# A change to a kernel

A Trainium2 kernel in raw Bass for eight cores. Each change is traced through the code before it is run; then its result is given, and at the end why.

## The inputs

From the reference program:

~~~python
kernel_name = 'mk_seq_postln_d1_jaxref_1024_0453b4'
def setup_inputs(seed: int = 0):
    np.random.seed(seed)
    _w = jnp.asarray
    def _L0_attn_setup():
        import jax, jax.numpy as jnp
        import numpy as np
        D_MODEL = 1024
        N_HEADS = 16
        D_LATENT = 256
        HEAD_DIM = D_MODEL // N_HEADS
        def apply_rope(x):
            B, T, H, D = x.shape
            inv_freq = 1.0 / 10000.0 ** (jnp.arange(0, D, 2, dtype=jnp.float32) / D)
            t = jnp.arange(T, dtype=jnp.float32)
            freqs = t[:, None] * inv_freq[None, :]
            sin_f = jnp.sin(freqs)[None, :, None, :]
            cos_f = jnp.cos(freqs)[None, :, None, :]
            x1, x2 = jnp.split(x, 2, axis=-1)
            return jnp.concatenate([x1 * cos_f - x2 * sin_f, x1 * sin_f + x2 * cos_f], axis=-1)
        key = jax.random.key(seed)
        ks = jax.random.split(key, 10)
        B, T = (4, 4096)
        s = lambda fan_in: 1.0 / np.sqrt(fan_in)
        return {'x': jax.random.normal(ks[0], (B, T, D_MODEL), dtype=jnp.float32), 'Wq': jax.random.normal(ks[1], (D_MODEL, D_MODEL), dtype=jnp.float32) * s(D_MODEL), 'bq': jnp.zeros((D_MODEL,), jnp.float32), 'Wdown': jax.random.normal(ks[2], (D_MODEL, D_LATENT), dtype=jnp.float32) * s(D_MODEL), 'bdown': jnp.zeros((D_LATENT,), jnp.float32), 'Wup': jax.random.normal(ks[3], (D_LATENT, 2 * D_MODEL), dtype=jnp.float32) * s(D_LATENT), 'bup': jnp.zeros((2 * D_MODEL,), jnp.float32), 'Wout': jax.random.normal(ks[4], (D_MODEL, D_MODEL), dtype=jnp.float32) * s(D_MODEL), 'bout': jnp.zeros((D_MODEL,), jnp.float32)}
    _L0_attn_in = _L0_attn_setup()
    def _L0_ffn_setup():
        import jax, jax.numpy as jnp
        import numpy as np
        DIM = 1024
        HIDDEN = 3072
        SCALE = 1.0 / 127.0
        def _dequant(w_int, dtype):
            return w_int.astype(dtype) * jnp.asarray(SCALE, dtype)
        key = jax.random.key(seed)
        k_x, k_g, k_u, k_d = jax.random.split(key, 4)
        x = jax.random.normal(k_x, (4, 2048, DIM), dtype=jnp.float32)
        w_gate = jax.random.randint(k_g, (HIDDEN, DIM), -127, 128, dtype=jnp.int32)
        w_up = jax.random.randint(k_u, (HIDDEN, DIM), -127, 128, dtype=jnp.int32)
        w_down = jax.random.randint(k_d, (DIM, HIDDEN), -127, 128, dtype=jnp.int32)
        return {'x': x, 'w_gate': w_gate, 'w_up': w_up, 'w_down': w_down}
    _L0_ffn_in = _L0_ffn_setup()
    _d = {
        "L0_attn_x": _L0_attn_in["x"],
        "L0_attn_Wq": _L0_attn_in["Wq"],
        "L0_attn_bq": _L0_attn_in["bq"],
        "L0_attn_Wdown": _L0_attn_in["Wdown"],
        "L0_attn_bdown": _L0_attn_in["bdown"],
        "L0_attn_Wup": _L0_attn_in["Wup"],
        "L0_attn_bup": _L0_attn_in["bup"],
        "L0_attn_Wout": _L0_attn_in["Wout"],
        "L0_attn_bout": _L0_attn_in["bout"],
        "L0_ffn_w_gate": _L0_ffn_in["w_gate"],
        "L0_ffn_w_up": _L0_ffn_in["w_up"],
        "L0_ffn_w_down": _L0_ffn_in["w_down"],
    }
    _x0 = _d["L0_attn_x"]
    _d["L0_attn_x"] = jax.random.normal(jax.random.fold_in(jax.random.key(seed), 1), (4, 8192, 1024), dtype=_x0.dtype)
    del _x0
    return _d
~~~

## The kernel

This version passes the check below. Parts that the changes do not touch are left out, as marked.

~~~python
import contextlib
import itertools
import numpy as np
import ml_dtypes
import concourse.bass as bass
import concourse.mybir as mybir
from concourse.bass_utils import run_bass_kernel_spmd
F32 = mybir.dt.float32
BF16 = mybir.dt.bfloat16
I32 = mybir.dt.int32
AF = mybir.ActivationFunctionType
ALU = mybir.AluOpType
AX = mybir.AxisListType
NCORES = 8
D = 1024
NH = 16
HD = 64
DL = 256
FF = 3072
TPC = 4096
ST = 512
NST = TPC // ST
NCH = TPC // 128
NB = 4
NM = FF // 128
EPS = 1e-5
SCL_FF = 1.0 / (127.0 * 127.0)
FIRST = ["L0", "L1"] + [f"K{j}" for j in range(8)] + [f"Q{j}" for j in range(8)]
VALUES = [f"V{m}{n}" for m in range(4) for n in range(2)]
PART = {
    (0, 0): ["L0", "L1", "V00"], (0, 1): ["Q0", "V01"],
# ... lines 32 to 35 left out
PART0 = {
    (0, 0): VALUES, (0, 1): [],
    (1, 0): ["L0", "L1"], (1, 1): ["V00", "V01", "V10", "V11", "Q0", "Q1"],
    (2, 0): ["V20", "V21", "V30", "V31", "Q2"], (2, 1): ["K0", "K1", "K2", "Q3"],
    (3, 0): ["Q4", "K3", "Q5"], (3, 1): ["K4", "K5", "Q6", "K6", "Q7", "K7"],
}
LEAD = 5
def on_act(s, u):
    return {"L": 1, "V": 0, "Q": 2, "K": 0 if s and u in ("K5", "K7") else 2}[u[0]]
def on_dve(s, u):
    return {"L": 0, "V": 1, "Q": 0, "K": 2 - on_act(s, u)}[u[0]]
def build_units():
    units = [(0, u) for u in FIRST]
    span = {}
    for s in range(1, NST):
        for c in range(4):
            for part in range(2):
                a = len(units)
                units += [(0 if s == 1 and c == 0 else s, u) for u in (PART0 if s == 1 else PART)[c, part]]
                span[s - 1, c, part] = (a, len(units))
    act = list(itertools.accumulate(on_act(s, u) for s, u in units))
    dve = list(itertools.accumulate(on_dve(s, u) for s, u in units))
    return units, span, act, dve
def build_nc():
    nc = bass.Bass("TRN2", target_bir_lowering=False)
    xt_d = nc.dram_tensor("xt", [NST, 128, 8 * ST], F32, kind="ExternalInput")
    xr_d = nc.dram_tensor("xr", [TPC, D], F32, kind="ExternalInput")
    wq_d = nc.dram_tensor("wq", [128, 8192], F32, kind="ExternalInput")
    wd_d = nc.dram_tensor("wd", [128, 2048], F32, kind="ExternalInput")
    wupk_d = nc.dram_tensor("wupk", [128, 2048], F32, kind="ExternalInput")
    wupv_d = nc.dram_tensor("wupv", [128, 2048], F32, kind="ExternalInput")
    wout_d = nc.dram_tensor("wout", [128, 8192], F32, kind="ExternalInput")
    wgu_d = nc.dram_tensor("wgu", [NM, 128, 2048], I32, kind="ExternalInput")
    wdn_d = nc.dram_tensor("wdn", [128, NM * 1024], I32, kind="ExternalInput")
    bias_d = nc.dram_tensor("bias", [128, 37], F32, kind="ExternalInput")
    bv_d = nc.dram_tensor("bv", [128, 1024], F32, kind="ExternalInput")
    bo_d = nc.dram_tensor("bo", [128, 1024], F32, kind="ExternalInput")
    odd_d = nc.dram_tensor("odd", [128, 16], I32, kind="ExternalInput")
    y_d = nc.dram_tensor("y", [TPC, D], F32, kind="ExternalOutput")
    v_s = [nc.dram_tensor(f"v_s{i}", [128, 4096], BF16) for i in range(2)]
    x1_s = nc.dram_tensor("x1_s", [TPC, D], BF16)
    wgu_s = nc.dram_tensor("wgu_s", [NM, 128, 2048], BF16)
    units, span, act_upto, dve_upto = build_units()
    NU = len(units)
    place = {(s, u): n for n, (s, u) in enumerate(units)}
    done = [max(place[s, u] for u in FIRST) for s in range(NST)]
# ... lines 82 to 84 left out
    late = contextlib.ExitStack()
    early = contextlib.ExitStack()
    stage = contextlib.ExitStack()
    with ctx:
        def sb(name, shape, dt, where=ctx):
            return where.enter_context(nc.sbuf_tensor(name, shape, dt))
        def sem(name):
            return ctx.enter_context(nc.semaphore(name))
        bias = sb("bias_sb", [128, 37], F32)
        bq, bk, bl, parity = bias[:, 0:16], bias[:, 16:32], bias[:, 32:34], bias[:, 34:36]
# ... lines 95 to 98 left out
        rstd = [sb(f"rstd{i}", [128, 1], F32) for i in range(2)]
        ve = [sb(f"ve{i}", [128, 1], F32) for i in range(2)]
        nmr = [sb(f"nmr{i}", [128, 1], F32) for i in range(2)]
        wgu = [sb(f"wgu{i}", [128, 2048], BF16) for i in range(4)]
        x1t0 = sb("x1t0", [128, 8 * 1024], BF16)
        sil = [sb(f"sil{i}", [128, 512], BF16) for i in range(4)]
        th = [sb(f"th{i}", [128, 512], F32) for i in range(2)]
        qh0 = sb("qh0", [128, 4096], BF16, late)
        kh0 = sb("kh0", [128, 4096], BF16, late)
        xt_f = sb("xt_f", [128, 4096], F32, stage)
        wd_f = sb("wd_f", [128, 2048], F32, stage)
        wupk_f = sb("wupk_f", [128, 2048], F32, stage)
        wq_f = sb("wq_f", [128, 8192], F32, stage)
        stage.close()
        wout = sb("wout_sb", [128, 8192], BF16, late)
        vg = [sb(f"vg{i}", [128, 4096], BF16, late) for i in range(2)]
        xb = [sb(f"xb{i}", [128, 1024], F32, late) for i in range(4)]
        qh = [qh0, sb("qh1", [128, 4096], BF16, late)]
        kh = [kh0, sb("kh1", [128, 4096], BF16, late)]
# ... lines 118 to 124 left out
        pt = [sb(f"pt{i}", [128, 512], BF16, late) for i in range(2)]
        zb = [sb(f"zb{i}", [128, 2048], BF16, late) for i in range(2)]
        ot = [sb(f"ot{i}", [128, 1024], BF16, late) for i in range(2)]
        x1b = [sb(f"x1b{i}", [128, 1024], BF16, late) for i in range(2)]
        bo = sb("bo_sb", [128, 1024], F32, late)
        wq = sb("wq_sb", [128, 8192], BF16, early)
        wd = sb("wd_sb", [128, 2048], BF16, early)
        wupk = sb("wupk_sb", [128, 2048], BF16, early)
        wupv = sb("wupv_sb", [128, 2048], BF16, early)
        bv = sb("bv_sb", [128, 1024], F32, early)
        xt = [sb(f"xt{i}", [128, 8 * ST], BF16, early) for i in range(2)]
        lat = sb("lat", [128, 2 * ST], BF16, early)
        vst = sb("vst", [128, 4096], BF16, early)
# ... lines 138 to 147 left out
        sp_ = ctx.enter_context(nc.psum_tensor("sp", [128, 2048], F32))
        pj = [ctx.enter_context(nc.psum_tensor(f"pj{i}", [128, 512], F32)) for i in range(4)]
        c_ld, bv_ld, bo_ld = sem("c_ld"), sem("bv_ld"), sem("bo_ld")
        xt0_ld = [sem(f"xt0_ld{c}") for c in range(8)]
        wd_ld, wk_ld = [sem(f"wd_ld{i}") for i in range(2)], [sem(f"wk_ld{i}") for i in range(2)]
        wq_ld = [sem(f"wq_ld{j}") for j in range(8)]
        wv_ld, wo_ld = sem("wv_ld"), sem("wo_ld")
        xt_ld = [sem(f"xt_ld{i}") for i in range(2)]
        xr_ld = [sem(f"xr_ld{i}") for i in range(4)]
        v_st, v_ld = sem("v_st"), [sem(f"v_ld{i}") for i in range(2)]
# ... lines 158 to 161 left out
        x1t_ld = [sem(f"x1t_ld{i}") for i in range(2)]
        x1r_ld = [sem(f"x1r_ld{i}") for i in range(3)]
        y_st = [sem(f"y_st{i}") for i in range(3)]
        dve_cast = sem("dve_cast")
        pe_ring, pe_s, pe_av, pe_o = sem("pe_ring"), sem("pe_s"), sem("pe_av"), sem("pe_o")
        act_ring, dve_ring = sem("act_ring"), sem("dve_ring")
        act_pk, dve_pk, dve_max, dve_sub = sem("act_pk"), sem("dve_pk"), sem("dve_max"), sem("dve_sub")
        act_exp, dve_sum, dve_rec, dve_wz = sem("act_exp"), sem("dve_sum"), sem("dve_rec"), sem("dve_wz")
        pool_pr, dve_pt, dve_z, act_ot = sem("pool_pr"), sem("dve_pt"), sem("dve_z"), sem("act_ot")
        pool_zero, pool_xb = sem("pool_zero"), sem("pool_xb")
# ... lines 172 to 174 left out
        dve_h, pe_dn, dve_r2, act_y = sem("dve_h"), sem("pe_dn"), sem("dve_r2"), sem("act_y")
        spg = sp_[:, :].rearrange("p (n c t) -> p n c t", n=16, t=2)
        def sync_prog(sp):
            sp.dma_start(wd_f[:, 0:1024], wd_d[:, 0:1024]).then_inc(wd_ld[0], 16)
            for c in range(8):
                sp.dma_start(xt_f[:, c * ST:(c + 1) * ST], xt_d[0, :, c * ST:(c + 1) * ST]).then_inc(xt0_ld[c], 16)
            sp.dma_start(wd_f[:, 1024:2048], wd_d[:, 1024:2048]).then_inc(wd_ld[1], 16)
            for i in range(2):
                sp.dma_start(wupk_f[:, 1024 * i:1024 * (i + 1)],
                             wupk_d[:, 1024 * i:1024 * (i + 1)]).then_inc(wk_ld[i], 16)
            for j in range(8):
                sp.dma_start(wq_f[:, j * 1024:(j + 1) * 1024], wq_d[:, j * 1024:(j + 1) * 1024]).then_inc(wq_ld[j], 16)
            def rows(j):
                sp.dma_start(xb[j % 4][:, :], xr_d[128 * j:128 * (j + 1), :]).then_inc(xr_ld[j % 4], 16)
            def values_out(s):
                sp.wait_ge(dve_ring, dve_upto[vdone[s]])
                sp.dma_start(v_s[s % 2][:, :], vst[:, :]).then_inc(v_st, 16)
            def values_in(s):
                sp.wait_ge(v_st, 16 * (s + 1))
                if s >= 2:
                    sp.wait_ge(pe_av, 8 * (s - 1))
                sp.dma_start(vg[s % 2][:, :].rearrange("p (i e) -> p i e", i=16),
                             bass.AP(v_s[s % 2], 0, [[256, 128], [32768, 16], [1, 256]])).then_inc(v_ld[s % 2], 16)
            def gate_up(n):
                sp.dma_start(wgu[n % 4][:, :], wgu_s[n % NM, :, :]).then_inc(wgu_ld[n % 4], 16)
            sp.wait_ge(dve_cast, 20)
            for j in range(4):
                rows(j)
            values_out(0)
            values_in(0)
            for k in range(NCH + 3):
                s, c = divmod(k, 4)
                if c == 3 and s + 1 < NST:
# ... lines 208 to 213 left out
                        x1_st[(k - 3) % 2], 16)
                    if k + 1 < NCH:
                        rows(k + 1)
                if k == 13:
                    sp.wait_ge(x1_st[0], 16 * 4)
                    sp.wait_ge(x1_st[1], 16 * 4)
                    x1_block(sp, 0)
# ... lines 221 to 251 left out
        def x1_block(sp, b):
            if b >= 2:
                sp.wait_ge(pe_gu, 4 * NM * (b - 1))
            for q in range(2):
                t0 = 1024 * b + 512 * q
                sp.dma_start_transpose(
                    x1t[b % 2][:, :].rearrange("p (c t) -> p c t", c=8)[:, :, 512 * q:512 * q + 512],
                    x1_s[t0:t0 + 512, :]).then_inc(x1t_ld[b % 2], 16)
        def y_store(sp, n):
            sp.wait_ge(act_y, n + 1)
            sp.dma_start(y_d[128 * n:128 * (n + 1), :], yb[n % 3][:, :]).then_inc(y_st[n % 3], 16)
        def gpsimd_prog(gp):
            gp.memset(zb[0][:, :], 0.0).then_inc(pool_zero, 1)
            gp.memset(zb[1][:, :], 0.0).then_inc(pool_zero, 1)
            gp.wait_ge(dve_cast, 17)
            gp.dma_start(wupv[:, :], wupv_d[:, :]).then_inc(wv_ld, 16)
            gp.dma_start(bv[:, :], bv_d[:, :]).then_inc(bv_ld, 16)
            gp.dma_start(xt[1][:, :], xt_d[1, :, :]).then_inc(xt_ld[1], 16)
            gp.dma_start(bo[:, :], bo_d[:, :]).then_inc(bo_ld, 16)
            gp.dma_start(wout[:, :], wout_d[:, :]).then_inc(wo_ld, 16)
            gp.wait_ge(c_ld, 32)
            def norm(j):
                gp.wait_ge(dve_mv, j + 1)
                if j >= 2:
                    if j - 2 < NCH:
                        gp.wait_ge(act_x1, j - 1)
                    else:
                        gp.wait_ge(act_y, j - 1 - NCH)
                gp.tensor_scalar_add(ve[j % 2][:, :], mv[j % 2][:, 1:2], EPS).then_inc(pool_ve, 1)
                gp.wait_ge(pool_ve, j + 1)
                gp.tensor_tensor(rstd[j % 2][:, :], ve[j % 2][:, :], mhalf, ALU.pow).then_inc(pool_rs, 1)
                gp.wait_ge(pool_rs, j + 1)
                gp.tensor_scalar(nmr[j % 2][:, :], mv[j % 2][:, 0:1], -1.0, rstd[j % 2][:, :],
                                 ALU.mult, ALU.mult).then_inc(pool_nm, 1)
            for k in range(NCH + 3):
                s, c = divmod(k, 4)
                if k < NCH and c == 0 and s + 2 < NST:
                    gp.wait_ge(pe_ring, xdone[s] + 1)
                    gp.dma_start(xt[s % 2][:, :], xt_d[s + 2, :, :]).then_inc(xt_ld[s % 2], 16)
                if 2 <= k < 2 + NM:
                    gp.dma_start(wgu_s[k - 2, :, :], wgu_d[k - 2, :, :]).then_inc(wgu_cv, 16)
                if k >= 3:
                    norm(k - 3)
                if k < NCH:
                    gp.wait_ge(dve_wz, k + 1)
                    if k >= 2:
                        gp.wait_ge(dve_pt, k - 1)
                    gp.tensor_mul(
                        pr[k % 2][:, :].rearrange("p (n t g) -> p n t g", n=16, t=2),
                        ex[k % 2][:, :].rearrange("p (n g) -> p n g", n=16).unsqueeze(2).broadcast_to([128, 16, 2, 16]),
                        wz[k % 2][:, :].rearrange("p (n t) -> p n t", n=16).unsqueeze(3).broadcast_to([128, 16, 2, 16]),
                    ).then_inc(pool_pr, 1)
                    if k == 0:
                        gp.wait_ge(bo_ld, 16)
                    gp.wait_ge(xr_ld[k % 4], 16 * (k // 4 + 1))
                    gp.tensor_add(xb[k % 4][:, :], xb[k % 4][:, :], bo[:, :]).then_inc(pool_xb, 1)
            gp.wait_ge(pe_o, 2 * NCH)
            gp.wait_ge(act_x1, NCH)
            gp.wait_ge(x1_st[0], 16 * (NCH // 2))
            gp.wait_ge(x1_st[1], 16 * (NCH // 2))
            for i in range(12):
                gp.wait_ge(pe_gu, 4 * (LEAD + i))
                gp.dma_start(wdn[:, 2048 * i:2048 * (i + 1)], wdn_d[:, 2048 * i:2048 * (i + 1)]).then_inc(wdn_ld, 16)
            for j in range(NCH, 2 * NCH):
                norm(j)
        banks = [[sp_[:, 512 * i:512 * (i + 1)] for i in range(4)], [p[:, :] for p in pj]]
        def tensor_prog(pe):
            def unit(n):
                s, u = units[n]
                out = pj[n % 4]
                if n >= 4:
                    pe.wait_ge(act_ring, act_upto[n - 4])
                    if dve_upto[n - 4]:
                        pe.wait_ge(dve_ring, dve_upto[n - 4])
                if u == "L0" and s:
                    pe.wait_ge(xt_ld[s % 2], 16 * ((s + 1) // 2 if s % 2 else s // 2))
                if u[0] == "L":
                    m = int(u[1])
                    if s == 0 and m == 1:
                        pe.wait_ge(dve_cast, 10)
                    for c in range(8):
                        if s == 0 and m == 0:
                            pe.wait_ge(dve_cast, c + 2)
                        mm = pe.matmul(out[:, :], wd[:, m * 1024 + c * 128:m * 1024 + (c + 1) * 128],
                                       xt[s % 2][:, c * ST:(c + 1) * ST], start=(c == 0), stop=(c == 7))
                elif u[0] == "V":
                    m, half = int(u[1]), int(u[2])
                    pe.wait_ge(act_ring, act_upto[place[s, "L1"]])
                    if s == 0:
                        pe.wait_ge(wv_ld, 16)
                    for c in range(2):
                        mm = pe.matmul(out[:, :], lat[:, c * ST + m * 128:c * ST + (m + 1) * 128],
                                       wupv[:, c * 1024 + half * 512:c * 1024 + (half + 1) * 512],
                                       start=(c == 0), stop=(c == 1))
                else:
                    j, nc_ = int(u[1]), 8 if u[0] == "Q" else 2
                    w, src = (wq, xt[s % 2]) if u[0] == "Q" else (wupk, lat)
                    if s == 0:
                        pe.wait_ge(dve_cast, 13 + j if u[0] == "Q" else 11 + j // 4)
                    if u[0] == "K":
                        pe.wait_ge(act_ring, act_upto[place[s, "L1"]])
                    for par in range(2):
                        for c in range(nc_):
                            x4 = src[:, c * ST:(c + 1) * ST].rearrange("p (k z r) -> p z k r", k=4, z=2)
                            a = (j * nc_ + c) * 128 + 64 * par
                            for z in range(2):
                                mm = pe.matmul(out[64 * z:64 * z + 64, 256 * par:256 * (par + 1)], w[:, a:a + 64],
                                               x4[:, z], start=(c == 0), stop=(c == nc_ - 1))
                mm.then_inc(pe_ring, 1)
            def gate_up(n, i, bank):
                up, t = divmod(i, 2)
                for c in range(8):
                    mm = pe.matmul(bank[i], wgu[n % 4][:, up * 1024 + c * 128:up * 1024 + (c + 1) * 128],
                                   x1t[n // NM % 2][:, c * 1024 + 512 * t:c * 1024 + 512 * (t + 1)],
                                   start=(c == 0), stop=(c == 7))
                mm.then_inc(pe_gu, 1)
            def lead(m, i):
                if m == 0 and i == 0:
                    pe.wait_ge(x1t_ld[0], 32)
                    pe.wait_ge(act_ring, act_upto[-1])
                    pe.wait_ge(dve_ring, dve_upto[-1])
                if i == 0:
                    pe.wait_ge(wgu_ld[m % 4], 16 * (m // 4 + 1))
                if m:
                    pe.wait_ge(dve_ga if i < 2 else dve_h, 2 * (m - 1) + i % 2 + 1)
                gate_up(m, i, banks[1])
            for n in range(len(FIRST)):
                unit(n)
            for k in range(NCH + 2):
                s, c = divmod(k, 4)
                if k < NCH:
                    pe.wait_ge(act_ring, act_upto[done[s]])
                    if dve_upto[done[s]]:
                        pe.wait_ge(dve_ring, dve_upto[done[s]])
                    if k >= 1:
                        pe.wait_ge(act_pk, 4 * k)
                        pe.wait_ge(dve_pk, 4 * k)
                    if k >= 3:
# ... lines 390 to 392 left out
                    for g in range(8):
                        for hf in range(2):
                            a = (8 * c + g) * 128
                            mm = pe.matmul(sp_[:, (8 * hf + g) * 128:(8 * hf + g + 1) * 128],
                                           qh[s % 2][64 * hf:64 * hf + 64, a:a + 128],
                                           kh[s % 2][64 * hf:64 * hf + 64, a:a + 128], start=True, stop=True)
                    mm.then_inc(pe_s, 1)
                if (s, c, 0) in span:
                    for n in range(*span[s, c, 0]):
# ... lines 402 to 405 left out
                if 1 <= k <= NCH:
# ... lines 407 to 416 left out
                    for hf in range(2):
                        for g in range(8):
                            i8 = 8 * hf + g
                            for par in range(2):
                                mm = pe.matmul(
                                    sp_[64 * par:64 * par + 64, 1024 + 512 * hf + 64 * g:1024 + 512 * hf + 64 * (g + 1)],
                                    vg[sj % 2][:, i8 * 256 + cj * 64:i8 * 256 + cj * 64 + 64],
                                    z4[:, i8, :, 16 * par:16 * par + 16], start=True, stop=True)
                        mm.then_inc(pe_av, 1)
                if k >= 2:
                    j = k - 2
                    if j == 0:
                        pe.wait_ge(wo_ld, 16)
                    if k < NCH:
                        pe.wait_ge(act_pk, 4 * (k + 1))
                        pe.wait_ge(dve_pk, 4 * (k + 1))
                    if j >= 1:
# ... lines 434 to 478 left out
        def head_of(buf, par, j):
            return buf[:, :].rearrange("p (m e) -> p m e", e=32)[:, :, 16 * par + 2 * j:16 * par + 2 * j + 2]
        def head_in(bank, par):
            return bank[:, 256 * par:256 * (par + 1)].rearrange("p (m e) -> p m e", e=2)
        def scalar_prog(act):
# ... lines 484 to 487 left out
            def unit(n):
                s, u = units[n]
                if u[0] == "V":
                    return
                act.wait_ge(pe_ring, n + 1)
                if u[0] == "L":
                    m = int(u[1])
                    if s and m == 0:
                        act.wait_ge(pe_ring, max(done[s - 1], vdone[s - 1]) + 1)
                    act.activation(lat[:, m * ST:(m + 1) * ST], pj[n % 4][:, :], AF.Identity,
                                   bias=bl[:, m:m + 1]).then_inc(act_ring, 1)
                    return
                j = int(u[1])
                if j == 0 and s >= 2:
                    act.wait_ge(pe_s, 4 * (s - 1))
                buf, b_ = (kh, bk) if u[0] == "K" else (qh, bq)
                for par in range(on_act(s, u)):
                    act.activation(head_of(buf[s % 2], par, j), head_in(pj[n % 4], par), AF.Identity,
                                   bias=b_[:, 8 * par + j:8 * par + j + 1]).then_inc(act_ring, 1)
            def tanh(m, t):
                act.wait_ge(pe_gu, 4 * m + t + 1)
                if m:
                    act.wait_ge(dve_h, 2 * (m - 1) + t + 1)
                act.activation(th[t][:, :], banks[1][t], AF.Tanh, scale=0.5 / 127.0).then_inc(act_th, 1)
            for n in range(len(FIRST)):
                unit(n)
            for k in range(NCH + 3):
                s, c = divmod(k, 4)
                part = [n for n in range(*span[s, c, 0])] if (s, c, 0) in span else []
                if k < NCH:
# ... lines 518 to 520 left out
                    for q in range(4):
                        act.activation(s1[k % 2][32 * q:32 * q + 32, :].rearrange("p (n g) -> p n g", n=16),
                                       spg[32 * q:32 * q + 32, :, 16 * q:16 * q + 16, 0],
                                       AF.Copy).then_inc(act_pk, 1)
                    first = [n for n in part if units[n][1][0] != "V"][:1]
                    for n in first:
# ... lines 527 to 531 left out
                    for n in part:
                        if n not in first:
                            unit(n)
                if k - (NCH - 4) in range(LEAD):
                    for t in range(2):
                        tanh(k - (NCH - 4), t)
                if 1 <= k <= NCH:
# ... lines 539 to 541 left out
                    for hf in range(2):
                        act.wait_ge(pe_av, 2 * j + hf + 1)
                        act.activation(
                            ot[j % 2][:, :].rearrange("p (j z m e) -> p z m j e", j=8, z=2, e=2)[:, hf],
                            sp_[:, 1024 + 512 * hf:1024 + 512 * (hf + 1)].rearrange("p (m j e) -> p m j e", j=8, e=2),
                            AF.Copy).then_inc(act_ot, 1)
                if k >= 3:
                    j = k - 3
# ... lines 550 to 572 left out
                    act.activation(yb[n % 3][:, :], yb[n % 3][:, :], AF.Identity, bias=nmr[j % 2][:, :],
                                   scale=rstd[j % 2][:, :]).then_inc(act_y, 1)
        def vector_prog(v):
            pieces = ([(wd_ld[0], wd, wd_f, 0, 1024)]
                      + [(xt0_ld[c], xt[0], xt_f, c * ST, (c + 1) * ST) for c in range(8)]
                      + [(wd_ld[1], wd, wd_f, 1024, 2048)]
                      + [(wk_ld[i], wupk, wupk_f, 1024 * i, 1024 * (i + 1)) for i in range(2)]
                      + [(wq_ld[j], wq, wq_f, 1024 * j, 1024 * (j + 1)) for j in range(8)])
            for landed, dst, src, a, b in pieces:
                v.wait_ge(landed, 16)
                v.tensor_copy(dst[:, a:b], src[:, a:b]).then_inc(dve_cast, 1)
            v.wait_ge(c_ld, 32)
            v.wait_ge(bv_ld, 16)
            def unit(n):
                s, u = units[n]
                if not on_dve(s, u):
                    return
                if u[0] == "V":
                    m, half = int(u[1]), int(u[2])
                    if s and m == 0 and half == 0:
                        v.wait_ge(v_st, 16 * s)
                    v.wait_ge(pe_ring, n + 1)
                    v.tensor_add(
                        vst[:, :].rearrange("p (g m d) -> p g m d", g=16, m=4)[:, 8 * half:8 * half + 8, m, :],
                        pj[n % 4][:, :].rearrange("p (g d) -> p g d", g=8),
                        bv[:, 512 * half:512 * (half + 1)].rearrange("p (g d) -> p g d", g=8)).then_inc(dve_ring, 1)
                    return
                j = int(u[1])
                if s >= 2:
                    v.wait_ge(pe_s, 4 * (s - 1))
                v.wait_ge(pe_ring, n + 1)
                for par in range(2):
                    v.tensor_scalar(head_of(kh[s % 2], par, j), head_in(pj[n % 4], par),
                                    bk[:, 8 * par + j:8 * par + j + 1], None, ALU.add).then_inc(dve_ring, 1)
            def norm(j, src):
                for i in range(2):
                    v.wait_ge(dve_res if j < NCH else dve_r2, 2 * (j % NCH) + i + 1)
                    if j >= 2:
                        v.wait_ge(dve_mv, j - 1)
                    v.bn_stats(st6[j % 2][:, 6 * i:6 * i + 6], src[:, 512 * i:512 * (i + 1)]).then_inc(dve_bn, 1)
                v.wait_ge(dve_bn, 2 * j + 2)
                if j >= 2:
                    v.wait_ge(pool_nm, j - 1)
                v.bn_aggr(mv[j % 2][:, :], st6[j % 2][:, :]).then_inc(dve_mv, 1)
            def lead(m, t):
                v.wait_ge(act_th, 2 * m + t + 1)
                v.scalar_tensor_tensor(th[t][:, :], th[t][:, :], 1.0, banks[1][t], ALU.add, ALU.mult).then_inc(dve_ga, 1)
                v.wait_ge(dve_ga, 2 * m + t + 1)
                v.wait_ge(pe_gu, 4 * m + 2 + t + 1)
                if m == 0:
                    v.wait_ge(pe_s, NCH - 4)
                v.scalar_tensor_tensor(h[:, m * 1024 + 512 * t:m * 1024 + 512 * (t + 1)], th[t][:, :], 0.5 / 127.0,
                                       banks[1][2 + t], ALU.mult, ALU.mult).then_inc(dve_h, 1)
            v.wait_ge(pool_zero, 2)
            for k in range(NCH + 3):
                s, c = divmod(k, 4)
                i = k % 2
                if k < NCH:
                    s3 = s1[i][:, :].rearrange("p (n g) -> p n g", n=16)
                    e3 = ex[i][:, :].rearrange("p (n g) -> p n g", n=16)
                    for q in range(4):
                        v.wait_ge(act_pk, 4 * k + q + 1)
                        v.copy_predicated(s3[32 * q:32 * q + 32],
                                          odd[32 * q:32 * q + 32, :].unsqueeze(1).broadcast_to([32, 16, 16]),
                                          spg[32 * q:32 * q + 32, :, 16 * q:16 * q + 16, 1]).then_inc(dve_pk, 1)
                    v.wait_ge(dve_pk, 4 * (k + 1))
                    v.tensor_reduce(mx[i][:, :], s3, AX.X, ALU.max).then_inc(dve_max, 1)
                    v.wait_ge(dve_max, k + 1)
                    v.tensor_sub(s3, s3, mx[i][:, :].unsqueeze(2).broadcast_to([128, 16, 16])).then_inc(dve_sub, 1)
                    if (s, c, 0) in span:
                        for n in range(*span[s, c, 0]):
                            unit(n)
                if k >= 3:
                    norm(k - 3, xb[(k - 3) % 4])
                if k < NCH:
                    v.wait_ge(act_exp, k + 1)
                    v.tensor_reduce(sm[i][:, :], e3, AX.X, ALU.add).then_inc(dve_sum, 1)
                    v.wait_ge(dve_sum, k + 1)
                    v.reciprocal(rz[i][:, :], sm[i][:, :]).then_inc(dve_rec, 1)
# ... lines 652 to 654 left out
                    v.tensor_mul(wz[i][:, :].rearrange("p (n t) -> p n t", n=16),
                                 rz[i][:, :].unsqueeze(2).broadcast_to([128, 16, 2]),
                                 parity.unsqueeze(1).broadcast_to([128, 16, 2])).then_inc(dve_wz, 1)
                if k - (NCH - 4) in range(LEAD):
                    for t in range(2):
                        lead(k - (NCH - 4), t)
                if k < NCH:
                    v.wait_ge(pool_pr, k + 1)
                    if k >= 2:
                        v.wait_ge(dve_z, 4 * (k - 1))
                    v.transpose(pt[i][:, :], pr[i][:, :]).then_inc(dve_pt, 1)
                if 2 <= k < NCH + 2:
                    j = k - 2
                    v.wait_ge(pool_xb, j + 1)
                    for n in range(2):
                        v.wait_ge(pe_o, 2 * j + n + 1)
                        v.tensor_add(xb[j % 4][:, 512 * n:512 * (n + 1)], sp_[:, 512 * n:512 * (n + 1)],
                                     xb[j % 4][:, 512 * n:512 * (n + 1)]).then_inc(dve_res, 1)
                if k < NCH:
                    v.wait_ge(dve_pt, k + 1)
                    if k >= 2:
                        v.wait_ge(pe_av, 2 * (k - 1))
                    for q in range(4):
                        v.tensor_copy(
                            zb[i][32 * q:32 * q + 32, :].rearrange("p (n e) -> p n e", n=16)[:, :, 32 * q:32 * q + 32],
                            pt[i][32 * q:32 * q + 32, :].rearrange("p (n e) -> p n e", n=16)).then_inc(dve_z, 1)
                    if (s, c, 1) in span:
                        for n in range(*span[s, c, 1]):
                            unit(n)
# ... lines 684 to 717 left out
def _lhsT_pieces(W):
    K, M = W.shape
    kc, mt = K // 128, M // 128
    return np.ascontiguousarray(
        W.reshape(kc, 128, mt, 128).transpose(1, 2, 0, 3).reshape(128, mt * kc * 128))
def _rhs_pieces(W):
    K, N = W.shape
    return np.ascontiguousarray(W.reshape(K // 128, 128, N).transpose(1, 0, 2).reshape(128, K // 128 * N))
def kernel(L0_attn_x, L0_attn_Wq, L0_attn_bq, L0_attn_Wdown, L0_attn_bdown,
# ... lines 727 to 736 left out
    bo = np.asarray(L0_attn_bout, dtype=np.float32)
# ... lines 738 to 745 left out
    bk = np.ascontiguousarray(bu3[:, :HD]).reshape(D)
    bv = np.ascontiguousarray(bu3[order, HD:]).reshape(D)
    bias = np.zeros((128, 37), dtype=np.float32)
    for half in range(2):
# ... lines 750 to 760 left out
    common = dict(
        wq=_lhsT_pieces(Wq), wd=_lhsT_pieces(Wd), wupk=_lhsT_pieces(wk), wupv=_rhs_pieces(wv),
        wout=_rhs_pieces(Wo), wgu=wgu, wdn=_rhs_pieces(np.ascontiguousarray(wdn.T)),
        bias=bias, bv=np.ascontiguousarray(np.tile(bv[None, :], (128, 1))),
        bo=np.ascontiguousarray(np.tile(bo[None, :], (128, 1))), odd=odd,
# ... lines 766 to 781 left out
~~~

## The check

Each version is built for the chip and then run in the instruction-level simulator with its race detector on. The run must end, and the outputs must be finite and agree with the reference within bounds. A version can fail by a data race, a semaphore race, a deadlock, NaN or inf, wrong values, a read of memory that it has not written, or a refusal by the build. The simulator fills memory that was never written with NaN and refuses most reads of bytes that still belong to an earlier tile.

## Change 1, to the kernel above

~~~diff
--- before.py
+++ after.py
@@ -25,7 +25,7 @@
 NM = FF // 128
 EPS = 1e-5
 SCL_FF = 1.0 / (127.0 * 127.0)
-FIRST = ["L0", "L1"] + [f"K{j}" for j in range(8)] + [f"Q{j}" for j in range(8)]
+FIRST = [f"Q{j}" for j in range(8)] + ["L0", "L1"] + [f"K{j}" for j in range(8)]
 VALUES = [f"V{m}{n}" for m in range(4) for n in range(2)]
 PART = {
     (0, 0): ["L0", "L1", "V00"], (0, 1): ["Q0", "V01"],
@@ -36,14 +36,12 @@
 PART0 = {
     (0, 0): VALUES, (0, 1): [],
     (1, 0): ["L0", "L1"], (1, 1): ["V00", "V01", "V10", "V11", "Q0", "Q1"],
-    (2, 0): ["V20", "V21", "V30", "V31", "Q2"], (2, 1): ["K0", "K1", "K2", "Q3"],
+    (2, 0): ["Q2", "V20", "V21", "V30", "V31"], (2, 1): ["K0", "K1", "K2", "Q3"],
     (3, 0): ["Q4", "K3", "Q5"], (3, 1): ["K4", "K5", "Q6", "K6", "Q7", "K7"],
 }
 LEAD = 5
-def on_act(s, u):
-    return {"L": 1, "V": 0, "Q": 2, "K": 0 if s and u in ("K5", "K7") else 2}[u[0]]
-def on_dve(s, u):
-    return {"L": 0, "V": 1, "Q": 0, "K": 2 - on_act(s, u)}[u[0]]
+def on_act(u):
+    return {"L": 1, "V": 0, "Q": 2, "K": 2}[u[0]]
 def build_units():
     units = [(0, u) for u in FIRST]
     span = {}
@@ -53,8 +51,8 @@
                 a = len(units)
                 units += [(0 if s == 1 and c == 0 else s, u) for u in (PART0 if s == 1 else PART)[c, part]]
                 span[s - 1, c, part] = (a, len(units))
-    act = list(itertools.accumulate(on_act(s, u) for s, u in units))
-    dve = list(itertools.accumulate(on_dve(s, u) for s, u in units))
+    act = list(itertools.accumulate(on_act(u) for _, u in units))
+    dve = list(itertools.accumulate(u[0] == "V" for _, u in units))
     return units, span, act, dve
 def build_nc():
     nc = bass.Bass("TRN2", target_bir_lowering=False)
@@ -85,6 +83,7 @@
     late = contextlib.ExitStack()
     early = contextlib.ExitStack()
     stage = contextlib.ExitStack()
+    stage0 = contextlib.ExitStack()
     with ctx:
         def sb(name, shape, dt, where=ctx):
             return where.enter_context(nc.sbuf_tensor(name, shape, dt))
@@ -99,6 +98,8 @@
         rstd = [sb(f"rstd{i}", [128, 1], F32) for i in range(2)]
         ve = [sb(f"ve{i}", [128, 1], F32) for i in range(2)]
         nmr = [sb(f"nmr{i}", [128, 1], F32) for i in range(2)]
+        wupv_f = sb("wupv_f", [128, 2048], F32, stage0)
+        stage0.close()
         wgu = [sb(f"wgu{i}", [128, 2048], BF16) for i in range(4)]
         x1t0 = sb("x1t0", [128, 8 * 1024], BF16)
         sil = [sb(f"sil{i}", [128, 512], BF16) for i in range(4)]
@@ -148,10 +149,12 @@
         sp_ = ctx.enter_context(nc.psum_tensor("sp", [128, 2048], F32))
         pj = [ctx.enter_context(nc.psum_tensor(f"pj{i}", [128, 512], F32)) for i in range(4)]
         c_ld, bv_ld, bo_ld = sem("c_ld"), sem("bv_ld"), sem("bo_ld")
-        xt0_ld = [sem(f"xt0_ld{c}") for c in range(8)]
+        xt0_ld = [sem(f"xt0_ld{c}") for c in range(4)]
+        xt1_ld = [sem(f"xt1_ld{i}") for i in range(2)]
         wd_ld, wk_ld = [sem(f"wd_ld{i}") for i in range(2)], [sem(f"wk_ld{i}") for i in range(2)]
         wq_ld = [sem(f"wq_ld{j}") for j in range(8)]
-        wv_ld, wo_ld = sem("wv_ld"), sem("wo_ld")
+        wv_ld = [sem(f"wv_ld{i}") for i in range(2)]
+        wo_ld = [sem(f"wo_ld{j}") for j in range(8)]
         xt_ld = [sem(f"xt_ld{i}") for i in range(2)]
         xr_ld = [sem(f"xr_ld{i}") for i in range(4)]
         v_st, v_ld = sem("v_st"), [sem(f"v_ld{i}") for i in range(2)]
@@ -162,7 +165,7 @@
         x1t_ld = [sem(f"x1t_ld{i}") for i in range(2)]
         x1r_ld = [sem(f"x1r_ld{i}") for i in range(3)]
         y_st = [sem(f"y_st{i}") for i in range(3)]
-        dve_cast = sem("dve_cast")
+        dve_cast, pool_cast, act_cast = sem("dve_cast"), sem("pool_cast"), sem("act_cast")
         pe_ring, pe_s, pe_av, pe_o = sem("pe_ring"), sem("pe_s"), sem("pe_av"), sem("pe_o")
         act_ring, dve_ring = sem("act_ring"), sem("dve_ring")
         act_pk, dve_pk, dve_max, dve_sub = sem("act_pk"), sem("dve_pk"), sem("dve_max"), sem("dve_sub")
@@ -175,15 +178,20 @@
         dve_h, pe_dn, dve_r2, act_y = sem("dve_h"), sem("pe_dn"), sem("dve_r2"), sem("act_y")
         spg = sp_[:, :].rearrange("p (n c t) -> p n c t", n=16, t=2)
         def sync_prog(sp):
-            sp.dma_start(wd_f[:, 0:1024], wd_d[:, 0:1024]).then_inc(wd_ld[0], 16)
-            for c in range(8):
-                sp.dma_start(xt_f[:, c * ST:(c + 1) * ST], xt_d[0, :, c * ST:(c + 1) * ST]).then_inc(xt0_ld[c], 16)
-            sp.dma_start(wd_f[:, 1024:2048], wd_d[:, 1024:2048]).then_inc(wd_ld[1], 16)
-            for i in range(2):
-                sp.dma_start(wupk_f[:, 1024 * i:1024 * (i + 1)],
-                             wupk_d[:, 1024 * i:1024 * (i + 1)]).then_inc(wk_ld[i], 16)
+            for c in range(4):
+                sp.dma_start(xt_f[:, c * 1024:(c + 1) * 1024], xt_d[0, :, c * 1024:(c + 1) * 1024]).then_inc(xt0_ld[c], 16)
             for j in range(8):
                 sp.dma_start(wq_f[:, j * 1024:(j + 1) * 1024], wq_d[:, j * 1024:(j + 1) * 1024]).then_inc(wq_ld[j], 16)
+            for landed, dst, src in ((wd_ld, wd_f, wd_d), (wk_ld, wupk_f, wupk_d), (wv_ld, wupv_f, wupv_d)):
+                for i in range(2):
+                    sp.dma_start(dst[:, 1024 * i:1024 * (i + 1)], src[:, 1024 * i:1024 * (i + 1)]).then_inc(landed[i], 16)
+            sp.dma_start(bv[:, :], bv_d[:, :]).then_inc(bv_ld, 16)
+            sp.wait_ge(dve_cast, 16)
+            for i, dst in enumerate((wd_f, wupk_f)):
+                sp.dma_start(dst[:, :], xt_d[1, :, 2048 * i:2048 * (i + 1)]).then_inc(xt1_ld[i], 16)
+            for j in range(8):
+                sp.dma_start(wq_f[:, j * 1024:(j + 1) * 1024], wout_d[:, j * 1024:(j + 1) * 1024]).then_inc(wo_ld[j], 16)
+            sp.dma_start(bo[:, :], bo_d[:, :]).then_inc(bo_ld, 16)
             def rows(j):
                 sp.dma_start(xb[j % 4][:, :], xr_d[128 * j:128 * (j + 1), :]).then_inc(xr_ld[j % 4], 16)
             def values_out(s):
@@ -197,11 +205,12 @@
                              bass.AP(v_s[s % 2], 0, [[256, 128], [32768, 16], [1, 256]])).then_inc(v_ld[s % 2], 16)
             def gate_up(n):
                 sp.dma_start(wgu[n % 4][:, :], wgu_s[n % NM, :, :]).then_inc(wgu_ld[n % 4], 16)
-            sp.wait_ge(dve_cast, 20)
+            values_out(0)
+            sp.wait_ge(pool_cast, 4)
+            values_in(0)
             for j in range(4):
+                sp.wait_ge(act_cast, j + 1)
                 rows(j)
-            values_out(0)
-            values_in(0)
             for k in range(NCH + 3):
                 s, c = divmod(k, 4)
                 if c == 3 and s + 1 < NST:
@@ -214,7 +223,7 @@
                         x1_st[(k - 3) % 2], 16)
                     if k + 1 < NCH:
                         rows(k + 1)
-                if k == 13:
+                if k == NCH - 8:
                     sp.wait_ge(x1_st[0], 16 * 4)
                     sp.wait_ge(x1_st[1], 16 * 4)
                     x1_block(sp, 0)
@@ -263,12 +272,11 @@
         def gpsimd_prog(gp):
             gp.memset(zb[0][:, :], 0.0).then_inc(pool_zero, 1)
             gp.memset(zb[1][:, :], 0.0).then_inc(pool_zero, 1)
-            gp.wait_ge(dve_cast, 17)
-            gp.dma_start(wupv[:, :], wupv_d[:, :]).then_inc(wv_ld, 16)
-            gp.dma_start(bv[:, :], bv_d[:, :]).then_inc(bv_ld, 16)
-            gp.dma_start(xt[1][:, :], xt_d[1, :, :]).then_inc(xt_ld[1], 16)
-            gp.dma_start(bo[:, :], bo_d[:, :]).then_inc(bo_ld, 16)
-            gp.dma_start(wout[:, :], wout_d[:, :]).then_inc(wo_ld, 16)
+            for i, src in enumerate((wd_f, wupk_f)):
+                gp.wait_ge(xt1_ld[i], 16)
+                for c in range(2):
+                    a = 2048 * i + 1024 * c
+                    gp.tensor_copy(xt[1][:, a:a + 1024], src[:, 1024 * c:1024 * (c + 1)]).then_inc(pool_cast, 1)
             gp.wait_ge(c_ld, 32)
             def norm(j):
                 gp.wait_ge(dve_mv, j + 1)
@@ -290,8 +298,14 @@
                     gp.dma_start(xt[s % 2][:, :], xt_d[s + 2, :, :]).then_inc(xt_ld[s % 2], 16)
                 if 2 <= k < 2 + NM:
                     gp.dma_start(wgu_s[k - 2, :, :], wgu_d[k - 2, :, :]).then_inc(wgu_cv, 16)
-                if k >= 3:
-                    norm(k - 3)
+                if 1 <= k <= NCH:
+                    j = k - 1
+                    if j == 0:
+                        gp.wait_ge(bo_ld, 16)
+                    gp.wait_ge(xr_ld[j % 4], 16 * (j // 4 + 1))
+                    if k < NCH:
+                        gp.wait_ge(act_pk, 4 * k + 1)
+                    gp.tensor_add(xb[j % 4][:, :], xb[j % 4][:, :], bo[:, :]).then_inc(pool_xb, 1)
                 if k < NCH:
                     gp.wait_ge(dve_wz, k + 1)
                     if k >= 2:
@@ -301,10 +315,8 @@
                         ex[k % 2][:, :].rearrange("p (n g) -> p n g", n=16).unsqueeze(2).broadcast_to([128, 16, 2, 16]),
                         wz[k % 2][:, :].rearrange("p (n t) -> p n t", n=16).unsqueeze(3).broadcast_to([128, 16, 2, 16]),
                     ).then_inc(pool_pr, 1)
-                    if k == 0:
-                        gp.wait_ge(bo_ld, 16)
-                    gp.wait_ge(xr_ld[k % 4], 16 * (k // 4 + 1))
-                    gp.tensor_add(xb[k % 4][:, :], xb[k % 4][:, :], bo[:, :]).then_inc(pool_xb, 1)
+                if k >= 3:
+                    norm(k - 3)
             gp.wait_ge(pe_o, 2 * NCH)
             gp.wait_ge(act_x1, NCH)
             gp.wait_ge(x1_st[0], 16 * (NCH // 2))
@@ -323,22 +335,22 @@
                     pe.wait_ge(act_ring, act_upto[n - 4])
                     if dve_upto[n - 4]:
                         pe.wait_ge(dve_ring, dve_upto[n - 4])
-                if u == "L0" and s:
-                    pe.wait_ge(xt_ld[s % 2], 16 * ((s + 1) // 2 if s % 2 else s // 2))
+                if u == "L0" and s == 1:
+                    pe.wait_ge(pool_cast, 4)
+                elif u == "L0" and s:
+                    pe.wait_ge(xt_ld[s % 2], 16 * (s // 2))
                 if u[0] == "L":
                     m = int(u[1])
-                    if s == 0 and m == 1:
-                        pe.wait_ge(dve_cast, 10)
+                    if s == 0:
+                        pe.wait_ge(dve_cast, 13 + m)
                     for c in range(8):
-                        if s == 0 and m == 0:
-                            pe.wait_ge(dve_cast, c + 2)
                         mm = pe.matmul(out[:, :], wd[:, m * 1024 + c * 128:m * 1024 + (c + 1) * 128],
                                        xt[s % 2][:, c * ST:(c + 1) * ST], start=(c == 0), stop=(c == 7))
                 elif u[0] == "V":
                     m, half = int(u[1]), int(u[2])
                     pe.wait_ge(act_ring, act_upto[place[s, "L1"]])
                     if s == 0:
-                        pe.wait_ge(wv_ld, 16)
+                        pe.wait_ge(dve_cast, 18)
                     for c in range(2):
                         mm = pe.matmul(out[:, :], lat[:, c * ST + m * 128:c * ST + (m + 1) * 128],
                                        wupv[:, c * 1024 + half * 512:c * 1024 + (half + 1) * 512],
@@ -347,7 +359,7 @@
                     j, nc_ = int(u[1]), 8 if u[0] == "Q" else 2
                     w, src = (wq, xt[s % 2]) if u[0] == "Q" else (wupk, lat)
                     if s == 0:
-                        pe.wait_ge(dve_cast, 13 + j if u[0] == "Q" else 11 + j // 4)
+                        pe.wait_ge(dve_cast, 5 + j if u[0] == "Q" else 15 + j // 4)
                     if u[0] == "K":
                         pe.wait_ge(act_ring, act_upto[place[s, "L1"]])
                     for par in range(2):
@@ -381,8 +393,6 @@
                 s, c = divmod(k, 4)
                 if k < NCH:
                     pe.wait_ge(act_ring, act_upto[done[s]])
-                    if dve_upto[done[s]]:
-                        pe.wait_ge(dve_ring, dve_upto[done[s]])
                     if k >= 1:
                         pe.wait_ge(act_pk, 4 * k)
                         pe.wait_ge(dve_pk, 4 * k)
@@ -426,7 +436,7 @@
                 if k >= 2:
                     j = k - 2
                     if j == 0:
-                        pe.wait_ge(wo_ld, 16)
+                        pe.wait_ge(act_cast, 8)
                     if k < NCH:
                         pe.wait_ge(act_pk, 4 * (k + 1))
                         pe.wait_ge(dve_pk, 4 * (k + 1))
@@ -501,7 +511,9 @@
                 if j == 0 and s >= 2:
                     act.wait_ge(pe_s, 4 * (s - 1))
                 buf, b_ = (kh, bk) if u[0] == "K" else (qh, bq)
-                for par in range(on_act(s, u)):
+                if u == "Q0" and s == 1:
+                    act.wait_ge(act_cast, 8)
+                for par in range(2):
                     act.activation(head_of(buf[s % 2], par, j), head_in(pj[n % 4], par), AF.Identity,
                                    bias=b_[:, 8 * par + j:8 * par + j + 1]).then_inc(act_ring, 1)
             def tanh(m, t):
@@ -532,6 +544,11 @@
                     for n in part:
                         if n not in first:
                             unit(n)
+                    if k == 0:
+                        for j in range(8):
+                            act.wait_ge(wo_ld[j], 16)
+                            act.activation(wout[:, j * 1024:(j + 1) * 1024], wq_f[:, j * 1024:(j + 1) * 1024],
+                                           AF.Copy).then_inc(act_cast, 1)
                 if k - (NCH - 4) in range(LEAD):
                     for t in range(2):
                         tanh(k - (NCH - 4), t)
@@ -573,11 +590,11 @@
                     act.activation(yb[n % 3][:, :], yb[n % 3][:, :], AF.Identity, bias=nmr[j % 2][:, :],
                                    scale=rstd[j % 2][:, :]).then_inc(act_y, 1)
         def vector_prog(v):
-            pieces = ([(wd_ld[0], wd, wd_f, 0, 1024)]
-                      + [(xt0_ld[c], xt[0], xt_f, c * ST, (c + 1) * ST) for c in range(8)]
-                      + [(wd_ld[1], wd, wd_f, 1024, 2048)]
+            pieces = ([(xt0_ld[c], xt[0], xt_f, c * 1024, (c + 1) * 1024) for c in range(4)]
+                      + [(wq_ld[j], wq, wq_f, 1024 * j, 1024 * (j + 1)) for j in range(8)]
+                      + [(wd_ld[i], wd, wd_f, 1024 * i, 1024 * (i + 1)) for i in range(2)]
                       + [(wk_ld[i], wupk, wupk_f, 1024 * i, 1024 * (i + 1)) for i in range(2)]
-                      + [(wq_ld[j], wq, wq_f, 1024 * j, 1024 * (j + 1)) for j in range(8)])
+                      + [(wv_ld[i], wupv, wupv_f, 1024 * i, 1024 * (i + 1)) for i in range(2)])
             for landed, dst, src, a, b in pieces:
                 v.wait_ge(landed, 16)
                 v.tensor_copy(dst[:, a:b], src[:, a:b]).then_inc(dve_cast, 1)
@@ -585,25 +602,16 @@
             v.wait_ge(bv_ld, 16)
             def unit(n):
                 s, u = units[n]
-                if not on_dve(s, u):
+                if u[0] != "V":
                     return
-                if u[0] == "V":
-                    m, half = int(u[1]), int(u[2])
-                    if s and m == 0 and half == 0:
-                        v.wait_ge(v_st, 16 * s)
-                    v.wait_ge(pe_ring, n + 1)
-                    v.tensor_add(
-                        vst[:, :].rearrange("p (g m d) -> p g m d", g=16, m=4)[:, 8 * half:8 * half + 8, m, :],
-                        pj[n % 4][:, :].rearrange("p (g d) -> p g d", g=8),
-                        bv[:, 512 * half:512 * (half + 1)].rearrange("p (g d) -> p g d", g=8)).then_inc(dve_ring, 1)
-                    return
-                j = int(u[1])
-                if s >= 2:
-                    v.wait_ge(pe_s, 4 * (s - 1))
+                m, half = int(u[1]), int(u[2])
+                if s and m == 0 and half == 0:
+                    v.wait_ge(v_st, 16 * s)
                 v.wait_ge(pe_ring, n + 1)
-                for par in range(2):
-                    v.tensor_scalar(head_of(kh[s % 2], par, j), head_in(pj[n % 4], par),
-                                    bk[:, 8 * par + j:8 * par + j + 1], None, ALU.add).then_inc(dve_ring, 1)
+                v.tensor_add(
+                    vst[:, :].rearrange("p (g m d) -> p g m d", g=16, m=4)[:, 8 * half:8 * half + 8, m, :],
+                    pj[n % 4][:, :].rearrange("p (g d) -> p g d", g=8),
+                    bv[:, 512 * half:512 * (half + 1)].rearrange("p (g d) -> p g d", g=8)).then_inc(dve_ring, 1)
             def norm(j, src):
                 for i in range(2):
                     v.wait_ge(dve_res if j < NCH else dve_r2, 2 * (j % NCH) + i + 1)
@@ -639,9 +647,6 @@
                     v.tensor_reduce(mx[i][:, :], s3, AX.X, ALU.max).then_inc(dve_max, 1)
                     v.wait_ge(dve_max, k + 1)
                     v.tensor_sub(s3, s3, mx[i][:, :].unsqueeze(2).broadcast_to([128, 16, 16])).then_inc(dve_sub, 1)
-                    if (s, c, 0) in span:
-                        for n in range(*span[s, c, 0]):
-                            unit(n)
                 if k >= 3:
                     norm(k - 3, xb[(k - 3) % 4])
                 if k < NCH:
@@ -655,6 +660,9 @@
                     v.tensor_mul(wz[i][:, :].rearrange("p (n t) -> p n t", n=16),
                                  rz[i][:, :].unsqueeze(2).broadcast_to([128, 16, 2]),
                                  parity.unsqueeze(1).broadcast_to([128, 16, 2])).then_inc(dve_wz, 1)
+                    if (s, c, 0) in span:
+                        for n in range(*span[s, c, 0]):
+                            unit(n)
                 if k - (NCH - 4) in range(LEAD):
                     for t in range(2):
                         lead(k - (NCH - 4), t)
@@ -663,21 +671,22 @@
                     if k >= 2:
                         v.wait_ge(dve_z, 4 * (k - 1))
                     v.transpose(pt[i][:, :], pr[i][:, :]).then_inc(dve_pt, 1)
-                if 2 <= k < NCH + 2:
-                    j = k - 2
-                    v.wait_ge(pool_xb, j + 1)
-                    for n in range(2):
+                for n in range(2):
+                    if 2 <= k < NCH + 2:
+                        j = k - 2
+                        v.wait_ge(pool_xb, j + 1)
                         v.wait_ge(pe_o, 2 * j + n + 1)
                         v.tensor_add(xb[j % 4][:, 512 * n:512 * (n + 1)], sp_[:, 512 * n:512 * (n + 1)],
                                      xb[j % 4][:, 512 * n:512 * (n + 1)]).then_inc(dve_res, 1)
+                    if k < NCH:
+                        v.wait_ge(dve_pt, k + 1)
+                        if k >= 2:
+                            v.wait_ge(pe_av, 2 * (k - 1))
+                        for q in range(2 * n, 2 * n + 2):
+                            v.tensor_copy(
+                                zb[i][32 * q:32 * q + 32, :].rearrange("p (n e) -> p n e", n=16)[:, :, 32 * q:32 * q + 32],
+                                pt[i][32 * q:32 * q + 32, :].rearrange("p (n e) -> p n e", n=16)).then_inc(dve_z, 1)
                 if k < NCH:
-                    v.wait_ge(dve_pt, k + 1)
-                    if k >= 2:
-                        v.wait_ge(pe_av, 2 * (k - 1))
-                    for q in range(4):
-                        v.tensor_copy(
-                            zb[i][32 * q:32 * q + 32, :].rearrange("p (n e) -> p n e", n=16)[:, :, 32 * q:32 * q + 32],
-                            pt[i][32 * q:32 * q + 32, :].rearrange("p (n e) -> p n e", n=16)).then_inc(dve_z, 1)
                     if (s, c, 1) in span:
                         for n in range(*span[s, c, 1]):
                             unit(n)
~~~

### Trace

1. Hunks in order.
 - `FIRST` becomes Q, L, K, and `PART0[(2,0)]` puts Q2 first.
 - `on_act` loses `s`, `on_dve` goes, and `dve` counts V only.
 - `stage0`/`wupv_f` is added, closed before `wgu`.
 - Semaphores: `xt0_ld` 4, `xt1_ld` 2, `wv_ld` 2, `wo_ld` 8, `pool_cast`, `act_cast`.
 - sync: new load order, reloads into `wd_f`, `wupk_f`, `wq_f`, rows after `act_cast`, `x1_block` moved to k=24.
 - gpsimd: casts `xt[1]`; `xb` add goes to k=j+1; `norm` goes after `pr`.
 - tensor: new `dve_cast` counts, `pool_cast`, `act_cast`; one `dve_ring` wait removed.
 - scalar: casts `wout`, takes all K.
 - vector: piece order, K branch removed, part-0 units after `dve_wz`, residual and `zb` interleaved.

2. Cast counts. The vector pieces are xt 1–4, wq 5–12, wd 13–14, wupk 15–16, wupv 17–18. Q j waits `5 + j`: wq piece j is number 5+j, and all xt is in. L m waits `13 + m`, and reads wd columns m*1024 onward. K waits `15 + j // 4`: K3 ends at column 1024, piece 15; K4 starts piece 16. V waits 18. The constants agree with the pieces.

3. Do the reused stage bytes collide? Offsets in KiB per partition from the end of `kh0`: xt_f 0–16, wd_f 16–24, wupk_f 24–32, wq_f 32–64. After `stage.close()`: wout 0–16, vg0 16–24, vg1 24–32, xb0–3 32–48, qh1 48–56, kh1 56–64.
 - The second loads into wd_f, wupk_f and wq_f follow `sp.wait_ge(dve_cast, 16)`, which covers the wq, wd and wupk casts. DVE had waited for the first loads.
 - wout is written by ACT after `wo_ld[j]`, whose DMA was issued after cast 16, so xt_f reads (casts 1–4) are finished.
 - vg0 and vg1 hold what the pool reads. `sp.wait_ge(pool_cast, 4)` stands before `values_in(0)`, and `values_in(1)` is later on the same queue.
 - xb[j] is exactly wq_f columns 1024j to 1024j+1023; `sp.wait_ge(act_cast, j + 1)` precedes `rows(j)`.
 - qh1 and kh1 lie over pieces 4–7. ACT waits `act_cast` 8 at Q0 of s=1. In `PART0`, Q0 is in (1,1) and K0 in (2,1), so kh1 follows.
 Each overlay has its own wait.

4. wupv_f over wgu0 and wgu1 (8 KiB over two of 4 KiB). It is loaded at start and read by casts 17–18. The wgu loads read `wgu_s`, which gpsimd fills from k=2, after `dve_wz` 2, itself after all casts. The load's own wait is in left-out lines; if it waits on `wgu_cv`, as reading `wgu_s` needs, the overwrite is ordered.

5. xt[1]. Pool copies wd_f to columns 0–2047 and wupk_f to 2048–4095, waiting `xt1_ld[i]`. PE L0 at s=1 waits `pool_cast` 4. Later `xt_ld[1]` gets its first 16 from s=3: wait 16*(3//2)=16; s=7: 48 after s=3,5,7. Even s: s=2 waits 16. The counts match the shifted stream. Operands are SBUF only, so pool is legal, and the sync DMAs keep F32 to F32, needing no cast, which the Trainium skill reserves on its DMA page to GpSimd-issued DMAs.

6. Reordered FIRST and `xdone`, defined in left-out lines 82–84. At s=0 the last xt reader is now L1 (index 9), not Q7 (7). A maximum over the readers gives 9; a fixed Q7 would let the k=0 DMA into xt[0] pass L0. The printed `done` is a maximum; `xdone` is not shown, so this stays an unseen line.

7. Removed DVE waits. K5 and K7 now go to ACT, so `act_upto[done[s]]` covers every qh and kh write. ACT takes two activations per Q or K and counts 2. The kh overwrite guard, `pe_s` 4*(s-1), is on ACT at j=0, ahead of later units on that in-order queue provided PART has K0 or Q0 first.

8. Could moving V units after `dve_wz` deadlock? The chain: ACT takes the first non-V unit (possibly before exp; lines 527–531 are left out), DVE V work waits exp, and PE unit n waits unit n-4.
 - k=0: eight V, no non-V first. ACT exponentiates, DVE reaches V00; PE's fifth V waits V00. ACT's `wo_ld` waits come later, and those DMAs are issued before `values_out(0)`.
 - k=1: L0, L1 need n-4 = V20, V21 of k=0, done.
 - k=2: with the old order Q2 would wait for V20 of its own part, a cycle. New Q2 waits n-4 = V10 from (1,1), done at the end of DVE k=1. V31 waits Q2, which ACT does first. K0 waits V20, in DVE part 0.
 - k=3: Q4 first; the part-0 predecessors are from k=2.
 - From s=2, PART's (0,0) starts with L0; other entries are left out, but a cycle needs four V ahead of the first non-V in one part.

9. Pool order. At k=5: xb[4%4] add for j=4 waits `xr_ld[0]` 32 and `act_pk` 21. rows(4) was issued at sync k=3 after x1 0. `act_pk` 21 needs ACT past k=4, which needs norm(1), in pool k=4. Then pr(5), then norm(2), whose `dve_mv` 3 is produced before `dve_wz` 6. DVE residual at k=6 needs `pool_xb` 5, set at pool k=5. Last: k=32 does j=31 without the `act_pk` wait; DVE k=33 uses it. No cycle appears.

10. Residual and zb interleave. At k=2 n=0: `pe_o` 1 comes from PE k=2 output projection, which needs `dve_pk` 12 (given) and AV of chunk 1 with z from DVE k=1. z(2) waits `pe_av` 2, from PE k=1. n=1 waits `pe_o` 2, not dependent on z(2). At k=0,1 the residual is skipped; at k=32,33 z is skipped. Quadrants q=0..3 are each copied once, so `dve_z` still rises by 4.

11. wout and bo. PE's first projection waits `act_cast` 8; all eight column ranges are covered. Pool's k=1 add waits `bo_ld`. bv is waited by DVE before units. bv and bo lie past the 64 KiB stage range, so early loading hits nothing staged.

12. `x1_block` at k=24 rather than 13. Tokens 0–1023 are chunks 0–7, four stores per `x1_st`, so 64 still suffices and is long met. PE's lead waits `x1t_ld[0]` 32; the first tanh is at k=28, after sync's k=24. x1t0 is a permanent buffer, untouched by stage0.

13. Weighing. No printed line yields a fault. The riskiest new access is the sync row load into xb[j] over the wout staging, closed by `sp.wait_ge(act_cast, j + 1)`; next is vg0 over the pool's source, closed by `sp.wait_ge(pool_cast, 4)`. What remains is the unseen `xdone` and PART entries, with a race or deadlock as the alternatives. The forecast is a pass.

Verdict before the run: it passes the check (chance of passing: 80 in 100).

### Result

The version passed the check. It also gave the right result on a Trainium2 chip.

## Why change 1 passed

A near version deadlocked:

~~~text
DeadlockException: Deadlock detected!
simulate(): machine quiescent with 5 timeline(s) still parked — deadlock:
  Core 0: DVE waits for ACT, ACT waits for PE, PE waits for DVE.
  Core 0: DVE is stuck at I-13994 (EventSemaphore, just before kernel.py:654): act_exp (Sem169) is 2 and must be >= 3. ACT I-12350 (Activation, kernel.py:543) would add 1, but comes 5 instructions after I-12345, where ACT is stuck; 29 more instructions would add to it.
[cut]
~~~

From that version to this one:

~~~diff
--- before.py
+++ after.py
@@ -37,5 +37,5 @@
     (0, 0): VALUES, (0, 1): [],
     (1, 0): ["L0", "L1"], (1, 1): ["V00", "V01", "V10", "V11", "Q0", "Q1"],
-    (2, 0): ["V20", "V21", "V30", "V31", "Q2"], (2, 1): ["K0", "K1", "K2", "Q3"],
+    (2, 0): ["Q2", "V20", "V21", "V30", "V31"], (2, 1): ["K0", "K1", "K2", "Q3"],
     (3, 0): ["Q4", "K3", "Q5"], (3, 1): ["K4", "K5", "Q6", "K6", "Q7", "K7"],
 }
~~~

The riskiest place is the move of the DVE part-0 units from after `tensor_sub` to after the `dve_wz` multiply. The V units now come behind `v.wait_ge(act_exp, k + 1)`. The line that keeps this right is `(2, 0): ["Q2", "V20", "V21", "V30", "V31"]`.

The deciding rule is in the code: with four `pj` banks, PE unit n waits for the drain of unit n-4.

In the near version Q2 follows the four V units, so its n-4 is V20, drained by DVE in the same part. At k=2 DVE waits for `act_exp` 3. The message puts ACT five instructions before the exp of `kernel.py:543`. By the diff's line numbers that is the line just above `for n in part:` and below `for n in first:`, so the loop over `first`, which at k=2 holds Q2, comes before exp. ACT's wait on PE there is `act.wait_ge(pe_ring, n + 1)` for Q2. PE waits for `dve_ring` of V20. The message agrees: DVE waits for ACT, ACT for PE, PE for DVE, with `act_exp` at 2 and 3 needed.

With Q2 first, n-4 is V10 of `(1, 1)`, which DVE drained at the end of k=1. V31 then waits for Q2, which ACT takes first.

The kernel before the change had the old order too. It was protected because its DVE ran part-0 units before the `act_exp` wait.

The trace in hindsight. The forecast was right. Step 8 decided it: it found the cycle of the old order, "Q2 would wait for V20 of its own part", and the new predecessor V10, which a recount confirms. Step 13 named the `xb` reload as riskiest, closed by `act_cast`; the near version failed at step 8's place instead.

Steps 4, 6, 7 and 8 leaned on left-out lines: the wgu wait, `xdone`, the rest of `PART`, and where ACT takes `first`. For those the pass settles the simulated run: no deadlock and no race was reported. The correct chip result is a separate observation, and does not prove every order on the chip.

To carry over. When a consumer's drain is moved behind a wait on another engine, recount for each unit that this other engine takes before it makes the awaited increment which earlier unit frees its bank, and check that this drain does not sit behind the same wait in the same trip.
